# A change to a kernel

A Trainium2 kernel in raw Bass. Each change is traced through the code before it is run; then its result is given, and at the end why.

## The inputs

From the reference program:

~~~python
kernel_name = 'mk_perceiver_d4_seqx_r8_5e0c7f'
~~~

The reference program's inputs, by name, type and shape:

~~~text
x: float32 [128, 32, 128]
ctx_2048: float32 [128, 257, 256]
mask_BxS2_if0: int32 [128, 257]
L0_xattn_W_in: float32 [128, 128]
L0_xattn_b_in: float32 [128]
L0_xattn_g_res: float32 [128]
L0_xattn_g_init: float32 [256]
L0_attn_Wq: float32 [128, 128]
L0_attn_Wk: float32 [128, 32]
L0_attn_Wv: float32 [128, 32]
L0_attn_Wo: float32 [128, 128]
L0_ffn_w_q: float32 [128, 2048]
L0_ffn_bn_gamma: float32 [2048]
L0_ffn_bn_beta: float32 [2048]
L0_ffn_keys: float32 [8, 32, 2, 128]
L0_ffn_down_embed: float32 [1024, 128]
L0_ffn_up_embed: float32 [1024, 128]
L1_xattn_w_qkv: float32 [384, 128]
L1_xattn_w_proj: float32 [128, 128]
L1_xattn_b_proj: float32 [128]
L1_attn_W_in: float32 [128, 512]
L1_attn_conv_w: float32 [256, 1, 4]
L1_attn_W_x: float32 [256, 32]
L1_attn_W_dt: float32 [16, 256]
L1_attn_b_dt: float32 [256]
L1_attn_W_Bp: float32 [16, 256]
L1_attn_D_param: float32 [256]
L1_attn_W_out: float32 [256, 128]
L1_ffn_W_fc: float32 [512, 128]
L1_ffn_ln_w: float32 [512]
L1_ffn_ln_b: float32 [512]
L1_ffn_W_proj: float32 [128, 512]
L2_xattn_Wq: float32 [128, 1024]
L2_xattn_Wkv: float32 [256, 2048]
L2_xattn_null_kv: float32 [2, 64]
L2_xattn_Wout: float32 [1024, 128]
L2_xattn_ln_scale: float32 [128]
L2_xattn_ln_bias: float32 [128]
L2_attn_Wq: float32 [128, 128]
L2_attn_bq: float32 [128]
L2_attn_Wk: float32 [128, 128]
L2_attn_bk: float32 [128]
L2_attn_Wv: float32 [128, 128]
L2_attn_bv: float32 [128]
L2_attn_temperature: float32 [16, 1, 1]
L2_ffn_w1: float32 [512, 128]
L2_ffn_b1: float32 [512]
L2_ffn_w2: float32 [128, 512]
L2_ffn_b2: float32 [128]
L3_xattn_W_in: float32 [128, 128]
L3_xattn_b_in: float32 [128]
L3_xattn_g_res: float32 [128]
L3_xattn_g_init: float32 [256]
L3_attn_Wf: float32 [128, 1, 1]
L3_attn_Wi: float32 [128, 1, 1]
L3_attn_Wh: float32 [128, 1, 1]
L3_ffn_W_lin: float32 [128, 128]
L3_ffn_b_lin: float32 [128]
L3_ffn_gate_w: float32 [8, 128]
L3_ffn_left: float32 [8, 128, 4]
L3_ffn_right: float32 [8, 4, 128]
~~~

## The kernel

This version passes the check below. Parts that the changes do not touch are left out, as marked.

~~~python
from contextlib import ExitStack
import concourse.bass as bass
import numpy as np
from concourse import mybir
F32 = mybir.dt.float32
BF16 = mybir.dt.bfloat16
I32 = mybir.dt.int32
U32 = mybir.dt.uint32
ALU = mybir.AluOpType
ACT = mybir.ActivationFunctionType
X = mybir.AxisListType.X
XY = mybir.AxisListType.XY
ds = bass.ds
B, SEQ, D = 128, 32, 128
CTX, CD = 257, 256
P = 128
BT = P // SEQ
TILES = B * SEQ // P
HEADS = 16
G = 4
# ... lines 21 to 41 left out
    scale = 1.0 / np.sqrt(hd)
# ... lines 43 to 46 left out
    lag = np.where((k >= j) & (k // SEQ == j // SEQ), k - j, 0)
# ... lines 48 to 52 left out
        self.nc, self.dram, self.sems = nc, dram, []
# ... lines 54 to 60 left out
        self.psum = ctx.enter_context(nc.psum_tensor("psum", [P, 8, 512], F32))
    def c(self, name):
        return self.const[:, CONST_AT[name]:CONST_AT[name] + CONST_WIDTHS[name]]
    def sem(self, name):
        handle = self.nc.alloc_semaphore(name=name)
        self.sems.append(handle)
        return handle
# ... lines 68 to 72 left out
    def __init__(self, core, stage, name, S, bank, transposed=True, rms=False, pack=1):
        nc = core.nc
        self.core, self.nc, self.S, self.bank, self.rms, self.pack = core, nc, S, bank, rms, pack
        sb = lambda n, w: stage.enter_context(nc.sbuf_tensor(f"{name}_front_{n}_sb", [P, S, w], F32))
# ... lines 77 to 79 left out
            self.xnT = sb("xnT", P)
        self.moments, self.rstd_done, self.normed, self.turned, self.xnT_done = (
            core.sem(f"{name}_front_{n}") for n in ("moments", "rstd_done", "normed", "turned", "xnT_done"))
    def streams(self, only):
        return range(self.S) if only is None else range(only, only + 1)
    def dve_moments(self, dve, n, only=None):
        dve.drain()
        for s in self.streams(only):
            self.nc.vector.bn_stats(self.stats[:, s, :], self.core.x[:, ds(n + s, 1), :])
        dve.drain()
        for s in self.streams(only):
            self.nc.vector.bn_aggr(self.mv[:, s, :], self.stats[:, s, :]).then_inc(self.moments, 1)
    def pool_rstd(self, pool, n, only=None):
        streams = self.streams(only)
        lo, hi, count = streams[0], streams[-1] + 1, len(streams)
        var = self.mv[:, lo:hi, 1:2]
        column = lambda k: self.var[:, lo:hi, k:k + 1]
        spread_s = lambda t: t[:, :].rearrange("p (s a) -> p s a", a=1).to_broadcast([P, count, 1])
        eps, half = spread_s(self.core.eps), spread_s(self.core.half)
        pool.wait_ge(self.moments, n + hi)
        self.nc.gpsimd.tensor_tensor(column(0), var, eps, ALU.add)
        if self.rms:
            pool.drain()
            self.nc.gpsimd.tensor_tensor(column(1), column(0), eps, ALU.mult)
            pool.drain()
            self.nc.gpsimd.tensor_tensor(column(0), column(1), var, ALU.add)
        pool.drain()
        self.nc.gpsimd.tensor_tensor(self.rstd[:, lo:hi, :], column(0), half, ALU.pow).then_inc(self.rstd_done, count)
    def dve_normalise(self, dve, n, only=None):
        for s in self.streams(only):
            dve.wait_ge(self.rstd_done, n + s + 1)
            self.nc.vector.tensor_scalar(self.xn[:, s, :], self.core.x[:, ds(n + s, 1), :], self.mv[:, s, 0:1],
                                         self.rstd[:, s, :], ALU.subtract, ALU.mult).then_inc(self.normed, 1)
    def pe_transpose(self, pe, n, only=None):
        for s in self.streams(only):
            pe.wait_ge(self.normed, n + s + 1)
            self.nc.tensor.transpose(self.bank(s)[:, 0:P], self.xn[:, s, :],
                                     self.core.c("ident")).then_inc(self.turned, 1)
    def act_copy(self, act, n, only=None):
# ... lines 119 to 123 left out
def load(eng, items, sem):
    for dst, src in items:
        eng.dma_start(dst, src).then_inc(sem, 16)
    return 16 * len(items)
def add_to_x(core, t, update):
    return core.nc.vector.tensor_tensor(core.x[:, ds(t, 1), :], core.x[:, ds(t, 1), :], update, ALU.add)
def over_steps(eng, steps, step):
    with eng.Fori(0, steps - 1) as it:
        step(it, True)
    step(steps - 1, False)
# ... lines 134 to 143 left out
    nc, dram = core.nc, core.dram
    LOADS = 4
    with ExitStack() as st:
        sb = lambda n, shape, dt=F32: st.enter_context(nc.sbuf_tensor(f"start_{n}", shape, dt))
# ... lines 148 to 161 left out
        halves = sb("halves", [P, TILES])
# ... lines 163 to 259 left out
def depool_cross(core, name):
    nc, dram = core.nc, core.dram
    S, PACK = 8, 4
    with ExitStack() as st:
        sb = lambda n, shape, dt=F32: st.enter_context(nc.sbuf_tensor(f"{name}_{n}", shape, dt))
# ... lines 265 to 271 left out
        front = Front(core, st, name, S, lambda s: core.psum[:, s // PACK, s % PACK * P:s % PACK * P + P], rms=True,
                      pack=PACK)
        out = lambda u: core.psum[:, 2 + u, :].rearrange("p (s d) -> p s d", d=D)
        w_in, w_done, copied, patch_done, x_b_done, out_done, added = (core.sem(f"{name}_{n}") for n in (
            "w_in", "w_done", "copied", "patch_done", "x_b_done", "out_done", "added"))
        block = st.enter_context(nc.Block())
        U = S // PACK
# ... lines 279 to 288 left out
            def step(it, more):
                for u in range(U):
                    pool.wait_ge(out_done, it * U + u + 1)
                    nc.gpsimd.tensor_tensor(patch[:, 4 * u:4 * u + 4, :], core.ctx_n[:, ds(it * S + 4 * u, PACK), :], g4,
                                            ALU.mult).then_inc(patch_done, 1)
                for u in range(U):
                    pool.wait_ge(added, it * U + u + 1)
                    nc.gpsimd.tensor_tensor(x_b[:, 4 * u:4 * u + 4, :], core.x[:, ds(it * S + 4 * u, PACK), :], b4,
                                            ALU.add).then_inc(x_b_done, 1)
                if more:
                    front.pool_rstd(pool, (it + 1) * S)
# ... lines 300 to 312 left out
            def step(it, more):
                if more:
                    front.dve_moments(dve, (it + 1) * S)
                    dve.wait_ge(front.turned, (it + 1) * S)
                    front.dve_normalise(dve, (it + 1) * S)
                for u in range(U):
                    dve.wait_ge(out_done, (it + 1) * U + u + 1)
                    x = core.x[:, ds(it * S + 4 * u, PACK), :]
                    dve.wait_ge(x_b_done, it * U + u + 1)
                    nc.vector.tensor_tensor(x, x_b[:, 4 * u:4 * u + 4, :], out(u), ALU.add).then_inc(added, 1)
# ... lines 323 to 347 left out
    nc, dram = core.nc, core.dram
    W = 4
    with ExitStack() as st:
        sb = lambda n, shape, dt=F32: st.enter_context(nc.sbuf_tensor(f"{name}_{n}", shape, dt))
# ... lines 352 to 366 left out
        front = Front(core, st, name, W, bank_a)
# ... lines 368 to 389 left out
            def step(t, j, live):
                if live(3):
                    normalise(t - 3, (j - 3) % W)
                if live(-1):
                    front.pool_rstd(pool, t + 1 - (j + 1) % W, only=(j + 1) % W)
                if live(1):
                    mask(t - 1, (j - 1) % W)
# ... lines 397 to 400 left out
            def turn_copy(t, s):
                act.wait_ge(turned, t + 1)
                nc.scalar.copy(probT[:, s, :, :], bank_a(s).rearrange("p (b w) -> p b w", b=BT)).then_inc(probT_done, 1)
# ... lines 404 to 413 left out
            def step(t, j, live):
                if live(0):
                    front.act_copy(act, t - j, only=j)
                if live(3):
                    turn_copy(t - 3, (j - 3) % W)
                if live(0):
                    v_copy(t, j)
                if live(3):
                    mix_copy(t - 3, (j - 3) % W)
                if live(2):
                    exp(t - 2, (j - 2) % W)
# ... lines 425 to 475 left out
            def project(t, s):
                pe.wait_ge(front.xnT_done, t + 1)
                for f in range(4):
                    nc.tensor.matmul(bank_b(s)[:, f * P:(f + 1) * P], w_qk[:, f, :], front.xnT[:, s, :], start=True, stop=True)
                for b in range(BT):
                    for g in range(G):
                        last = nc.tensor.matmul(bank_a(s)[32 * g:32 * g + 32, b * 32:(b + 1) * 32],
                                                front.xnT[:, s, b * 32:(b + 1) * 32], w_v[:, g, :], start=True, stop=True)
                last.then_inc(projected, 1)
# ... lines 485 to 490 left out
            def turn(t, s):
                pe.wait_ge(normal, t + 1)
                for b in range(BT):
                    last = nc.tensor.transpose(bank_a(s)[:, b * P:(b + 1) * P],
                                               prob[:, s, b * G:(b + 1) * G, :].rearrange("p g k -> p (g k)"), core.c("ident"))
                last.then_inc(turned, 1)
# ... lines 497 to 508 left out
            def step(t, j, live):
                if live(0):
                    if live(4):
                        pe.wait_ge(added, t - 3)
                    front.pe_transpose(pe, t - j, only=j)
                if live(3):
                    turn(t - 3, (j - 3) % W)
                if live(0):
                    project(t, j)
                if live(3):
                    mix(t - 3, (j - 3) % W)
                    out(t - 3, (j - 3) % W)
                if live(1):
                    score(t - 1, (j - 1) % W)
            pe.wait_ge(w_in, 16 * (2 + G))
            pipelined(pe, W, -1, 4, step)
def product_key_experts(core, name):
    nc, dram = core.nc, core.dram
    H, K, TOP, KG = 8, 32, 8, 16
    E = K * K
    with ExitStack() as outer:
        keep = lambda n, shape, dt=F32: outer.enter_context(nc.sbuf_tensor(f"{name}_{n}", shape, dt))
# ... lines 531 to 536 left out
        S, RING = 2, 4
        sb = keep
# ... lines 539 to 545 left out
        bias = sb("bias", [P, S, H])
# ... lines 547 to 558 left out
        front = Front(core, outer, f"{name}2", S, lambda s: core.psum[:, 7, 0:P])
# ... lines 560 to 635 left out
        def _(dve):
# ... lines 637 to 641 left out
            def tops(s, groups):
                for g in groups:
                    ins = nc.vector.max(top[:, s, g, :], sims[:, s, g, :])
# ... lines 645 to 760 left out
def query_keys(core, name, w_sim, b_sim, down, up, experts_in):
    nc, dram = core.nc, core.dram
    S, KG, K = 4, 16, 32
    TOKENS = B * SEQ
    with ExitStack() as st:
        sb = lambda n, shape, dt=F32: st.enter_context(nc.sbuf_tensor(f"{name}_keys_{n}", shape, dt))
# ... lines 767 to 780 left out
        halves = sb("halves", [P, KG])
        front = Front(core, st, f"{name}1", S, None, transposed=False)
# ... lines 783 to 803 left out
        def _(dve):
# ... lines 805 to 818 left out
            for k in range(4):
                ins = nc.vector.tensor_tensor(spread_w[:, k * 512:(k + 1) * 512], w_q[:, k * 512:(k + 1) * 512],
# ... lines 821 to 871 left out
def context_attention(core, name):
    nc, dram = core.nc, core.dram
    KEYS = CTX + SEQ
    scale = 8 ** -0.5
    with ExitStack() as outer:
        keep = lambda n, shape, dt=F32: outer.enter_context(nc.sbuf_tensor(f"{name}_{n}", shape, dt))
# ... lines 878 to 883 left out
        w_in, v_sent = core.sem(f"{name}_w_in"), core.sem(f"{name}_v_sent")
# ... lines 885 to 987 left out
        def _(act):
            def exps(t, b):
                for g in range(G):
                    act.wait_ge(maxed, (t * BT + b) * G + g + 1)
                    ins = nc.scalar.activation(prob[:, b % 2, g, :], scores(g), ACT.Exp, bias=nmax[:, b % 2, g:g + 1],
                                               accum_out=total[:, b % 2, g:g + 1])
                ins.then_inc(exped, 1)
            def tile(t, before, last):
                for b in range(BT):
# ... lines 997 to 1001 left out
                    nc.scalar.copy(endT[:, b % 2, :, :], turned_end).then_inc(end_copied, 1)
            act.wait_ge(zeroed, 1)
# ... lines 1004 to 1043 left out
        def _(pe):
            def score(t, b):
                pe.wait_ge(k_in[b], (t + 1) * 16)
                pe.wait_ge(prepared, t * BT + b + 1)
                for g in range(G):
                    rows = slice(32 * g, 32 * g + 32)
                    ins = nc.tensor.matmul(scores(g), q_bd[rows, b % 2, :, :].rearrange("p j w -> p (j w)"),
                                           k_all[rows, b, :], start=True, stop=True)
                ins.then_inc(scored, 1)
            def turn(t, b):
                n = t * BT + b
                turns = lambda k: [nc.tensor.transpose(turned_bank(k)[:, g, :], prob[:, b % 2, g, k * P:(k + 1) * P],
                                                       core.c("ident")) for g in range(G)][-1]
                pe.wait_ge(copied1, n + 1)
                turns(1).then_inc(turned1, 1)
                pe.wait_ge(copied0, n + 1)
                turns(0).then_inc(turned0, 1)
                pe.wait_ge(end_copied, n + 1)
                pe.wait_ge(ended, n + 1)
                for s in range(2):
                    ins = nc.tensor.transpose(turned_end[:, s, :],
                                              end[:, b % 2, 2 * s:2 * s + 2, :].rearrange("p g k -> p (g k)"), core.c("ident"))
                ins.then_inc(turned_tail, 1)
            def project(t):
                nc.tensor.matmul(OUT, attnT[:, :], w_proj[:, :], start=True, stop=False)
                nc.tensor.matmul(OUT, core.ones[0:1, :], b_proj[:, :], start=False, stop=True).then_inc(out_done, 1)
            def mix_values(t, b, before):
# ... lines 1071 to 1086 left out
                for g in range(G):
                    ins = nc.tensor.matmul(mix(g), v_end[:, g % 2, b, g // 2, :], endT[:, b % 2, g // 2, :],
                                           start=False, stop=True)
                ins.then_inc(mixed, 1)
# ... lines 1091 to 1100 left out
            pe.sem_inc(scored, BT)
            pe.sem_inc(spread_out, 2)
            pe.sem_inc(mixed, 2)
            for done in (copied0, copied1, end_copied):
                pe.sem_inc(done, 1)
# ... lines 1106 to 1111 left out
def own_qkv(core, name, qT, kT, v, v_rows, v_sent, scale, w_in, w_proj, b_proj):
    nc, dram = core.nc, core.dram
    S, U = 8, 2
    with ExitStack() as st:
        w = st.enter_context(nc.sbuf_tensor(f"{name}_w", [D, 3 * D], F32))
        front = Front(core, st, name, S, lambda s: core.psum[:, s // 4, s % 4 * P:s % 4 * P + P], pack=4)
        made, q_done, kv_done = (core.sem(f"{name}_own_{n}") for n in ("made", "q_done", "kv_done"))
# ... lines 1119 to 1133 left out
        def _(act):
            with act.Fori(0, TILES // S) as it:
                front.act_copy(act, it * S)
                for u in range(U):
                    act.wait_ge(made, it * U + u + 1)
                    nc.scalar.activation(qT[:, ds(it * S + 4 * u, 4), :], tiles(core.psum[:, 2 + u, :]), ACT.Copy,
                                         scale=scale).then_inc(q_done, 1)
# ... lines 1141 to 1149 left out
        @block.tensor
        def _(pe):
            pe.wait_ge(w_in, 48)
            pe.sem_inc(q_done, U)
            with pe.Fori(0, TILES // S) as it:
                front.pe_transpose(pe, it * S)
                for u in range(U):
                    xnT = front.xnT[:, 4 * u:4 * u + 4, :].rearrange("p s w -> p (s w)")
                    pe.wait_ge(front.xnT_done, it * S + 4 * u + 4)
                    pe.wait_ge(q_done, it * U + u + 1)
                    nc.tensor.matmul(core.psum[:, 2 + u, :], w[:, 0:D], xnT, start=True, stop=True)
                    nc.tensor.matmul(core.psum[:, 4 + u, :], w[:, D:2 * D], xnT, start=True, stop=True)
                    for s in range(4):
                        last = nc.tensor.matmul(core.psum[:, 6 + u, s * P:(s + 1) * P], front.xnT[:, 4 * u + s, :],
                                                w[:, 2 * D:3 * D], start=True, stop=True)
# ... lines 1165 to 1343 stand in the diff
    C = H // P
    with ExitStack() as st:
        sb = lambda n, shape, dt=F32: st.enter_context(nc.sbuf_tensor(f"{name}_{n}", shape, dt))
        w_fc = sb("w_fc", [D, H])
        w_proj = sb("w_proj", [P, C, D])
        ln_w = sb("ln_w", [P, C])
        ln_b = sb("ln_b", [P, C])
        row = sb("row", [1, D])
        mass = sb("mass", [P, 2])
        limit = sb("limit", [P, 2, 2])
        low = sb("low", [P, H])
        h = sb("h", [P, S, H])
        hT = sb("hT", [P, S, C, P])
        h_stats, h_mv = sb("h_stats", [P, S, 6]), sb("h_mv", [P, S, 2])
        h_var, h_rstd = sb("h_var", [P, S, 1]), sb("h_rstd", [P, S, 1])
        bank_a = lambda s: core.psum[:, 2 * s, :]
        bank_b = lambda s: core.psum[:, 2 * s + 1, :]
        front = Front(core, st, name, S, bank_a)
        (w_in, masses, summed, w_done, row_made, row_done, wide, gelued, h_moments, h_rstd_done, h_normed, turned,
         hT_done, out_done, added) = (core.sem(f"{name}_{n}") for n in (
# ... lines 1364 to 1371 left out
        def _(pool):
            def step(it, more):
                n = it * S
                for s in range(S):
                    pool.wait_ge(h_moments, n + s + 1)
                    nc.gpsimd.tensor_tensor(h_var[:, s, :], h_mv[:, s, 1:2], core.eps[:, :], ALU.add)
                pool.drain()
                for s in range(S):
                    nc.gpsimd.tensor_tensor(h_rstd[:, s, :], h_var[:, s, :], core.half[:, :],
                                            ALU.pow).then_inc(h_rstd_done, 1)
                if more:
                    front.pool_rstd(pool, n + S)
# ... lines 1384 to 1386 left out
        def _(act):
            act.wait_ge(row_made, 1)
            nc.scalar.copy(row[:, :], core.psum[0:1, 6, 0:D]).then_inc(row_done, 1)
            with act.Fori(0, TILES // S) as it:
# ... lines 1391 to 1395 left out
                for s in range(S):
                    act.wait_ge(turned, n + s + 1)
                    nc.scalar.copy(hT[:, s, :, :], bank_a(s).rearrange("p (c w) -> p c w", c=C)).then_inc(hT_done, 1)
        @block.vector
        def _(dve):
# ... lines 1401 to 1420 left out
            def step(it, more):
                n = it * S
                for s in range(S):
                    dve.wait_ge(gelued, n + s + 1)
                    nc.vector.bn_stats(h_stats[:, s, :], h[:, s, :])
                dve.drain()
                for s in range(S):
                    nc.vector.bn_aggr(h_mv[:, s, :], h_stats[:, s, :]).then_inc(h_moments, 1)
                for s in range(S):
                    dve.wait_ge(h_rstd_done, n + s + 1)
                    nc.vector.tensor_scalar(h[:, s, :], h[:, s, :], h_mv[:, s, 0:1], h_rstd[:, s, :], ALU.subtract,
                                            ALU.mult).then_inc(h_normed, 1)
                if more:
                    front.dve_moments(dve, n + S)
                    front.dve_normalise(dve, n + S)
                for s in range(S):
                    dve.wait_ge(out_done, n + s + 1)
                    add_to_x(core, n + s, bank_b(s)[:, 0:D]).then_inc(added, 1)
# ... lines 1439 to 1442 left out
        def _(pe):
# ... lines 1444 to 1451 left out
            pe.sem_inc(added, S)
            pe.wait_ge(row_done, 1)
            with pe.Fori(0, TILES // S) as it:
                n = it * S
                front.pe_transpose(pe, n)
                for s in range(S):
                    pe.wait_ge(added, n + s + 1)
                    pe.wait_ge(front.xnT_done, n + s + 1)
                    nc.tensor.matmul(bank_b(s), front.xnT[:, s, :], w_fc[:, :], start=True, stop=True).then_inc(wide, 1)
                for s in range(S):
# ... lines 1462 to 1465 left out
                    last.then_inc(turned, 1)
# ... lines 1467 to 1472 left out
def wide_context_attention(core, name):
    with ExitStack() as outer:
        keep = lambda n, shape, dt=F32: outer.enter_context(core.nc.sbuf_tensor(f"{name}_{n}", shape, dt))
# ... lines 1476 to 1479 left out
        xnT = keep("xnT", [D, TILES, P])
# ... lines 1481 to 1485 left out
def fold_weights(core, name, m_h, u_h, w_null, v_null, last_rows):
    nc, dram = core.nc, core.dram
    F = 64
    with ExitStack() as st:
        sb = lambda n, shape, dt=F32: st.enter_context(nc.sbuf_tensor(f"{name}_{n}", shape, dt))
# ... lines 1491 to 1494 left out
        rows = sb("rows", [B, HEADS, D])
        rows_made, rows_done, rows_out = (core.sem(f"{name}_{n}") for n in ("rows_made", "rows_done", "rows_out"))
        qk_in, vo_in, diag_done, m_made, m_out, u_made, u_out, null_made = (core.sem(f"{name}_{n}") for n in (
# ... lines 1498 to 1569 left out
def transposed_tokens(core, name, xnT, w_null, null_tok):
    nc = core.nc
    S, U = 8, 2
    with ExitStack() as st:
        front = Front(core, st, name, S, lambda s: core.psum[:, s // 4, s % 4 * P:s % 4 * P + P], transposed=False, pack=4)
# ... lines 1575 to 1606 left out
def wide_attention(core, name, st, m_h, u_h, v_null, last_rows, xnT, null_tok):
    nc, dram = core.nc, core.dram
# ... lines 1609 to 1612 left out
    sb = lambda n, shape, dt=F32: st.enter_context(nc.sbuf_tensor(f"{name}_{n}", shape, dt))
# ... lines 1614 to 1636 left out
     lastT_done, mixed, mix_out, tail_in, out_done, z_copied, z_done, z_used) = (core.sem(f"{name}_{n}") for n in (
         "ln_in", "zeroed", "q_made", "q_out", "null_first", "null_rest", "scored", "maxed", "exped",
         "scaled", "turned", "probT_done", "lastT_done", "mixed", "mix_out", "tail_in", "out_done", "z_copied",
         "z_done", "z_used"))
# ... lines 1641 to 1722 left out
    def _(act):
        def exps(t, u):
            s = u % 2
            act.wait_ge(maxed, t * UNITS + u + 1)
            for g in range(2):
                ins = nc.scalar.activation(prob[:, s, g, :], scores(s)[:, g, :], ACT.Exp,
                                           bias=nmax[:, s, g:g + 1], accum_out=total[:, s, g:g + 1])
# ... lines 1730 to 1879 left out
def folded_attention(core, name):
    nc, dram = core.nc, core.dram
    S = 4
    CH = S * BT
    with ExitStack() as st:
        sb = lambda n, shape, dt=F32: st.enter_context(nc.sbuf_tensor(f"{name}_{n}", shape, dt))
# ... lines 1886 to 1889 left out
        bias = sb("bias", [P, 3 * D])
# ... lines 1891 to 1893 left out
        rows = sb("rows", [P, 2, 3, CH, SEQ])
# ... lines 1895 to 1905 left out
        front = Front(core, st, name, S, bank_a)
# ... lines 1907 to 1935 left out
                def step(it, more):
                    if more:
                        front.dve_moments(dve, (it + 1) * S)
                        dve.wait_ge(front.turned, (it + 1) * S)
                        front.dve_normalise(dve, (it + 1) * S)
                    for s in range(S):
                        dve.wait_ge(projected, it * S + s + 1)
                        nc.vector.tensor_tensor(qkv[:, ds(it * S + s, 1), :, :].rearrange("p t f d -> p (t f d)"),
                                                bank_b(s)[:, 0:3 * D], bias[:, :], ALU.add).then_inc(qkv_done, 1)
# ... lines 1945 to 2069 left out
def quantised_ffn(core, name):
    nc, dram = core.nc, core.dram
    S, H = 4, 512
    C = H // P
    ROUND = 1.5 * 2.0 ** 23
    with ExitStack() as st:
        sb = lambda n, shape, dt=F32: st.enter_context(nc.sbuf_tensor(f"{name}_{n}", shape, dt))
# ... lines 2077 to 2093 left out
        scale = sb("scale", [P, 2])
# ... lines 2095 to 2098 left out
        front = Front(core, st, name, S, bank_a, transposed=False)
# ... lines 2100 to 2120 left out
        def _(act):
            with act.Fori(0, TILES // S) as it:
# ... lines 2123 to 2126 left out
                for s in range(S):
                    act.wait_ge(wide, n + s + 1)
                    nc.scalar.activation(h[:, ds(n + s, 1), :], bank_b(s), ACT.Gelu,
                                         scale=scale[:, 0:1]).then_inc(gelued, 1)
# ... lines 2131 to 2256 left out
def min_gru(core, name):
    nc, dram = core.nc, core.dram
    S, U = 8, 2
    N = S // U * P
    with ExitStack() as st:
        sb = lambda n, shape, dt=F32: st.enter_context(nc.sbuf_tensor(f"{name}_{n}", shape, dt))
        w = sb("w", [D, 3])
        neg = sb("neg", [D, 3])
        soft = sb("soft", [P, U, 2, N])
# ... lines 2266 to 2272 left out
        bank = lambda s: core.psum[:, s // 4, s % 4 * P:s % 4 * P + P]
        front = Front(core, st, name, S, bank, pack=4)
        unit = lambda u: front.xnT[:, u * 4:u * 4 + 4, :].rearrange("p s w -> p (s w)")
        (w_in, signed, softs, diffs, gates, states, out_done) = (core.sem(f"{name}_{n}") for n in (
            "w_in", "signed", "softs", "diffs", "gates", "states", "out_done"))
# ... lines 2278 to 2307 left out
        def _(dve):
            dve.wait_ge(w_in, 16)
            nc.vector.tensor_scalar(neg[:, :], w[:, :], -1.0, None, ALU.mult)
            def step(it, more):
# ... lines 2312 to 2356 left out
def lora_experts(core, name):
    nc, dram = core.nc, core.dram
    S, E, R = 4, 8, 4
    with ExitStack() as st:
        sb = lambda n, shape, dt=F32: st.enter_context(nc.sbuf_tensor(f"{name}_{n}", shape, dt))
# ... lines 2362 to 2365 left out
        gate = sb("gate", [P, S, E])
# ... lines 2367 to 2375 left out
        front = Front(core, st, name, S, bank_a)
        (w_in, gated, shifted, exped, weighted, turned, narrowT_done, out_done) = (core.sem(f"{name}_{n}") for n in (
# ... lines 2378 to 2388 left out
        def _(act):
            with act.Fori(0, TILES // S) as it:
# ... lines 2391 to 2396 left out
                for s in range(S):
                    act.wait_ge(turned, n + s + 1)
                    nc.scalar.copy(narrowT[:, s, :], bank_a(s)[0:E * R, 0:P]).then_inc(narrowT_done, 1)
        @block.vector
        def _(dve):
            def step(it, more):
# ... lines 2403 to 2448 left out
        def _(pe):
            pe.wait_ge(w_in, 64)
            with pe.Fori(0, TILES // S) as it:
                n = it * S
                front.pe_transpose(pe, n)
                for s in range(S):
                    pe.wait_ge(front.xnT_done, n + s + 1)
                    nc.tensor.matmul(bank_a(s)[:, P:P + E + E * R], front.xnT[:, s, :], w_gate[:, :], start=True,
                                     stop=True).then_inc(gated, 1)
                for s in range(S):
                    pe.wait_ge(weighted, n + s + 1)
                    nc.tensor.transpose(bank_a(s)[0:E * R, 0:P],
                                        narrow[:, s, :, :].rearrange("p e r -> p (e r)"),
                                        core.c("ident")).then_inc(turned, 1)
# ... lines 2463 to 2468 left out
def finish(core):
    nc = core.nc
    stored = core.sem("stored")
# ... lines 2472 to 2478 left out
        core = Core(nc, dram, ctx)
# ... lines 2480 to 2499 left out
def layouts(v):
# ... lines 2501 to 2513 left out
    a["L0_ffn_w_q"] = v["L0_ffn_w_q"]
    a["L0_ffn_w_q_T"] = v["L0_ffn_w_q"].T.reshape(16, P, D).transpose(1, 0, 2)
    a["L0_ffn_keys"] = v["L0_ffn_keys"].transpose(3, 2, 0, 1).reshape(P, 16, 32)
    a["L0_ffn_gamma"] = v["L0_ffn_bn_gamma"].reshape(16, P).T
    a["L0_ffn_beta"] = v["L0_ffn_bn_beta"].reshape(16, P).T
    a["L0_ffn_down_T"] = v["L0_ffn_down_embed"].T
    a["L0_ffn_up"] = v["L0_ffn_up_embed"].reshape(8, P, D).transpose(1, 0, 2)
    a["ctx_T"] = v["ctx_2048"].transpose(0, 2, 1)
    qk_rows, v_by_half = np.split(v["L1_xattn_w_qkv"], [2 * D])
    a["L1_xattn_w_qkv_T"] = np.concatenate([qk_rows, v_by_half.reshape(2, 2, 32, D).transpose(1, 0, 2, 3).reshape(D, D)]).T
    a["L1_xattn_w_proj_T"] = v["L1_xattn_w_proj"].T
    a["L1_xattn_b_proj"] = v["L1_xattn_b_proj"].reshape(1, D)
    halves = lambda t: t.reshape(2, P, -1).transpose(1, 0, 2)
    a["L1_attn_W_in"] = v["L1_attn_W_in"].reshape(D, 4, P)
    a["L1_attn_W_x"] = halves(v["L1_attn_W_x"])
# ... lines 2529 to 2535 stand in the diff
    a["L1_ffn_W_proj_T"] = v["L1_ffn_W_proj"].T.reshape(4, P, D).transpose(1, 0, 2)
    a["L1_ffn_ln_w"] = v["L1_ffn_ln_w"].reshape(4, P).T
    a["L1_ffn_ln_b"] = v["L1_ffn_ln_b"].reshape(4, P).T
    F = 64
    heads = lambda w: w.reshape(-1, HEADS, F).transpose(2, 1, 0)
    a["L2_xattn_WqT"] = heads(v["L2_xattn_Wq"])
    a["L2_xattn_WkT"] = heads(v["L2_xattn_Wkv"][:, 0:HEADS * F])
    a["L2_xattn_WvT"] = heads(v["L2_xattn_Wkv"][:, HEADS * F:])
    a["L2_xattn_Wo"] = v["L2_xattn_Wout"].reshape(HEADS, F, D).transpose(1, 0, 2)
    a["L2_xattn_null_kv_T"] = v["L2_xattn_null_kv"].T
    a["L2_xattn_ln_scale"] = v["L2_xattn_ln_scale"].reshape(1, D)
    a["L2_xattn_ln_bias"] = v["L2_xattn_ln_bias"].reshape(1, D)
    a["L2_xattn_ctx_last_T"] = v["ctx_2048"][:, CTX - 1, :].T.reshape(2, P, B).transpose(1, 0, 2)
    a["L2_attn_Wqkv"] = np.concatenate([v[f"L2_attn_W{f}"] for f in "qkv"], axis=1)
# ... lines 2550 to 2567 left out
    dram = {k: nc.dram_tensor(f"{k}_dram", a.shape, mybir.dt.from_np(a.dtype), kind="ExternalInput").ap()
            for k, a in arrays.items()}
# ... lines 2570 to 2573 left out
~~~

## The check

Each version is built for the chip and then run in the instruction-level simulator with its race detector on. The run must end, and the outputs must be finite and agree with the reference within bounds. A version can fail by a data race, a semaphore race, a deadlock, NaN or inf, wrong values, a read of memory that it has not written, or a refusal by the build. The simulator fills memory that was never written with NaN and refuses most reads of bytes that still belong to an earlier tile.

## Change 1, to the kernel above

~~~diff
--- before.py
+++ after.py
@@ -1165,179 +1165,209 @@
                     last.then_inc(made, 1)
 def gated_scan(core, name):
     nc, dram = core.nc, core.dram
-    V, W, C, N = 2, 4, 2, 512
-    S = V * W
-    R = 16
+    W, C, N, R = 4, 2, 512, 16
+    STEPS = TILES // W
+    TAPS = 4
+    TOP = 1.0
     with ExitStack() as st:
         sb = lambda n, shape, dt=F32: st.enter_context(nc.sbuf_tensor(f"{name}_{n}", shape, dt))
         w_in = sb("w_in", [D, 2 * C, P])
-        w_x = sb("w_x", [P, C, 2 * R])
-        w_dt = sb("w_dt", [2 * R, C, P])
-        w_bp = sb("w_bp", [2 * R, C, P])
+        taps = sb("taps", [D, TAPS, C, P])
+        w_u = sb("w_u", [D, TAPS, C, P])
+        w_x = sb("w_x", [P, C, G, 2 * R])
+        w_low = sb("w_low", [P, P])
         w_out = sb("w_out", [P, C, D])
-        taps = sb("taps", [P, C, 4])
         b_dt = sb("b_dt", [P, C])
+        below = sb("below", [P, C])
         skip = sb("skip", [P, C])
-        conv = sb("conv", [P, V, C, N])
-        u = sb("u", [P, V, C, N])
-        z = sb("z", [P, V, C, N])
-        low = sb("low", [2 * R, V, N])
-        soft = sb("soft", [P, V, C, N])
-        dt = sb("dt", [P, V, C, N])
-        ub = sb("ub", [P, V, C, N])
-        y = sb("y", [P, V, C, N])
-        bank = lambda v, k: core.psum[:, 4 * v + k, :]
-        in_bank = (1, 2, 3, 0)
-        b_bank = (3, 0)
-        front = Front(core, st, name, S, lambda s: bank(s // W, 0)[:, s % W * P:(s % W + 1) * P], transposed=False)
-        xnT = sb("xnT", [D, V, N])
-        (wts_in, zeroed, in_done, conv_first, conv_done, u_done, low_made, low_done, dt_made, b_made, soft_done, y_done,
-         out_done) = (core.sem(f"{name}_{n}") for n in (
-             "wts_in", "zeroed", "in_done", "conv_first", "conv_done", "u_done", "low_made", "low_done", "dt_made",
-             "b_made", "soft_done", "y_done", "out_done"))
-        z_made, z_out, dt_read, added = (core.sem(f"{name}_{n}") for n in ("z_made", "z_out", "dt_read", "added"))
+        u = sb("u", [P, 3, C, N])
+        z = sb("z", [P, 3, C, N])
+        low = sb("low", [P, 2, N])
+        soft = sb("soft", [P, 2, C, N])
+        ub = sb("ub", [P, C, N])
+        y = sb("y", [P, 2, C, N])
+        xnT = sb("xnT", [D, 2, N])
+        x_bank, low_bank = core.psum[:, 0, :], core.psum[:, 1, :]
+        u_bank, z_bank, dt_bank = (lambda c, k=k: core.psum[:, k + c, :] for k in (2, 4, 6))
+        front = Front(core, st, name, W, lambda s: x_bank[:, s * P:(s + 1) * P], transposed=False)
+        (cleared, wts_in, scaled, u_made, u_done, z_made, z_done, low_made, low_done, dt_made, b_made, soft_in, soft_done,
+         ub_done, y_done, out_done, added) = (core.sem(f"{name}_{n}") for n in (
+             "cleared", "wts_in", "scaled", "u_made", "u_done", "z_made", "z_done", "low_made", "low_done", "dt_made",
+             "b_made", "soft_in", "soft_done", "ub_done", "y_done", "out_done", "added"))
         block = st.enter_context(nc.Block())
         seqs = lambda t: t.rearrange("p (b t) -> p b t", t=SEQ)
-        STEPS = TILES // S
+        within = lambda t: 0 <= t < STEPS
         @block.sync
         def _(sp):
-            sp.wait_ge(zeroed, 1)
-            load(sp, [(w_in[:, :, :], dram[f"{name}_W_in"]), (w_x[:, :, :], dram[f"{name}_W_x"]),
-                      (w_dt[0:R, :, :], dram[f"{name}_W_dt"]), (w_bp[R:2 * R, :, :], dram[f"{name}_W_Bp"]),
-                      (w_out[:, :, :], dram[f"{name}_W_out"]), (taps[:, :, :], dram[f"{name}_conv_w"]),
+            load(sp, [(w_in[:, :, :], dram[f"{name}_W_in"]),
+                      (taps[:, :, :, :].rearrange("p a c w -> p (a c w)"), dram[f"{name}_taps"].to_broadcast([D, TAPS * C * P])),
+                      (w_out[:, :, :], dram[f"{name}_W_out"]),
                       (b_dt[:, :], dram[f"{name}_b_dt"]), (skip[:, :], dram[f"{name}_D_param"])], wts_in)
+            load(sp, [(w_x[:, :, g, :], dram[f"{name}_W_x"]) for g in range(G)], wts_in)
+            sp.wait_ge(cleared, 1)
+            for c in range(C):
+                load(sp, [(w_low[32 * c:32 * c + R, :], dram[f"{name}_W_dt"][:, c, :]),
+                          (w_low[64 + 32 * c + R:96 + 32 * c, :], dram[f"{name}_W_Bp"][:, c, :])], wts_in)
+        WEIGHTS = 16 * (5 + G + 2 * C)
         @block.gpsimd
         def _(pool):
-            nc.gpsimd.memset(w_dt[:, :, :], 0.0)
-            nc.gpsimd.memset(w_bp[:, :, :], 0.0).then_inc(zeroed, 1)
-            with pool.Fori(0, STEPS) as it:
-                front.pool_rstd(pool, it * S)
+            nc.gpsimd.memset(w_low[:, :], 0.0).then_inc(cleared, 1)
+            front.pool_rstd(pool, 0)
+            pool.wait_ge(wts_in, WEIGHTS)
+            for a in range(TAPS):
+                nc.gpsimd.tensor_tensor(w_u[:, a, :, :], w_in[:, 0:C, :], taps[:, a, :, :], ALU.mult)
+            nc.gpsimd.tensor_scalar(below[:, :], b_dt[:, :], -1.0, TOP, ALU.mult, ALU.add).then_inc(scaled, 1)
+            for t in range(1, STEPS):
+                front.pool_rstd(pool, t * W)
         @block.scalar
         def _(act):
-            act.wait_ge(wts_in, 128)
-            with act.Fori(0, STEPS) as it:
-                for v in range(V):
-                    act.wait_ge(front.turned, it * S + (v + 1) * W)
-                    nc.scalar.copy(xnT[:, v, :], bank(v, 0)).then_inc(front.xnT_done, 1)
-                n = it * V * C
-                for v in range(V):
-                    for c in range(C):
-                        act.wait_ge(in_done, n + v * C + c + 1)
-                        nc.scalar.activation(conv[:, v, c, :], bank(v, 1 + c), ACT.Copy,
-                                             scale=taps[:, c, 3:4]).then_inc(conv_first, 1)
-                for v in range(V):
-                    act.wait_ge(z_made, it * V + v + 1)
-                    for c in range(C):
-                        ins = nc.scalar.activation(z[:, v, c, :], bank(v, in_bank[C + c]), ACT.Silu)
-                    ins.then_inc(z_out, 1)
-                for v in range(V):
-                    for c in range(C):
-                        act.wait_ge(conv_done, n + v * C + c + 1)
-                        nc.scalar.activation(u[:, v, c, :], conv[:, v, c, :], ACT.Silu).then_inc(u_done, 1)
-                for v in range(V):
-                    act.wait_ge(low_made, it * V + v + 1)
-                    nc.scalar.copy(low[:, v, :], bank(v, 0)[0:2 * R, :]).then_inc(low_done, 1)
-                for v in range(V):
-                    for c in range(C):
-                        act.wait_ge(dt_read, n + v * C + c + 1)
-                        nc.scalar.activation(soft[:, v, c, :], bank(v, 1 + c), ACT.Abs, bias=b_dt[:, c:c + 1])
+            def turn_copy(t):
+                act.wait_ge(front.turned, (t + 1) * W)
+                nc.scalar.copy(xnT[:, t % 2, :], x_bank).then_inc(front.xnT_done, 1)
+            def low_copy(t):
+                act.wait_ge(low_made, t + 1)
+                nc.scalar.copy(low[:, t % 2, :], low_bank).then_inc(low_done, 1)
+            def shortfall(t):
+                if t >= 2:
+                    act.wait_ge(y_done, t - 1)
+                for c in range(C):
+                    act.wait_ge(dt_made, t * C + c + 1)
+                    nc.scalar.activation(soft[:, t % 2, c, :], dt_bank(c), ACT.Relu, scale=-1.0,
+                                         bias=below[:, c:c + 1]).then_inc(soft_in, 1)
+            def softplus(t):
+                both = soft[:, t % 2, :, :]
+                nc.scalar.activation(both, both, ACT.Exp, scale=-1.0, bias=TOP)
                 act.drain()
-                for v in range(V):
-                    nc.scalar.activation(soft[:, v, :, :], soft[:, v, :, :], ACT.Exp, scale=-1.0)
-                act.drain()
-                for v in range(V):
-                    nc.scalar.activation(soft[:, v, :, :], soft[:, v, :, :], ACT.Ln, bias=1.0).then_inc(soft_done, 1)
+                nc.scalar.activation(both, both, ACT.Ln, bias=1.0).then_inc(soft_done, 1)
+            def gates(t):
+                if t >= 3:
+                    act.wait_ge(y_done, t - 2)
+                for c in range(C):
+                    act.wait_ge(u_made, t * C + c + 1)
+                    nc.scalar.activation(u[:, t % 3, c, :], u_bank(c), ACT.Silu).then_inc(u_done, 1)
+                for c in range(C):
+                    act.wait_ge(z_made, t * C + c + 1)
+                    nc.scalar.activation(z[:, t % 3, c, :], z_bank(c), ACT.Silu).then_inc(z_done, 1)
+            act.wait_ge(scaled, 1)
+            for t in range(-1, STEPS + 2):
+                if within(t - 2):
+                    shortfall(t - 2)
+                if within(t - 1):
+                    low_copy(t - 1)
+                if within(t + 1):
+                    turn_copy(t + 1)
+                if within(t - 2):
+                    softplus(t - 2)
+                if within(t):
+                    gates(t)
         @block.vector
         def _(dve):
-            dve.wait_ge(wts_in, 128)
-            def step(it, more):
-                n = it * V * C
-                for v in range(V):
-                    for tap in range(3):
-                        lag = 3 - tap
-                        for c in range(C):
-                            if tap == 0:
-                                dve.wait_ge(conv_first, n + v * C + c + 1)
-                            nc.vector.scalar_tensor_tensor(
-                                seqs(conv[:, v, c, :])[:, :, lag:], seqs(bank(v, 1 + c))[:, :, 0:SEQ - lag],
-                                taps[:, c, tap:tap + 1], seqs(conv[:, v, c, :])[:, :, lag:], ALU.mult, ALU.add)
-                        dve.drain()
-                    dve.sem_inc(conv_done, C)
-                for v in range(V):
-                    for c in range(C):
-                        dve.wait_ge(dt_made, n + v * C + c + 1)
-                        nc.vector.tensor_scalar(dt[:, v, c, :], bank(v, 1 + c), b_dt[:, c:c + 1], 0.0,
-                                                ALU.add, ALU.max).then_inc(dt_read, 1)
-                    for c in range(C):
-                        dve.wait_ge(b_made, n + v * C + c + 1)
-                        nc.vector.tensor_tensor(ub[:, v, c, :], u[:, v, c, :], bank(v, b_bank[c]), ALU.mult)
-                    dve.drain()
-                if more:
-                    front.dve_moments(dve, (it + 1) * S)
-                    front.dve_normalise(dve, (it + 1) * S)
-                for v in range(V):
-                    dve.wait_ge(soft_done, it * V + v + 1)
-                    nc.vector.tensor_tensor(dt[:, v, :, :], dt[:, v, :, :], soft[:, v, :, :], ALU.add)
-                    dve.drain()
-                    nc.vector.tensor_scalar(dt[:, v, :, :], dt[:, v, :, :], 1e-4, 1.0, ALU.max, ALU.min)
-                    dve.drain()
-                    nc.vector.tensor_scalar(dt[:, v, :, :], dt[:, v, :, :], -1.0, 1.0, ALU.mult, ALU.add)
-                    dve.drain()
-                    nc.vector.memset(dt[:, v, :, :].rearrange("p c (b t) -> p (c b) t", t=SEQ)[:, :, 0:1], 0.0)
-                    dve.drain()
-                    for c in range(C):
-                        nc.vector.tensor_tensor_scan(y[:, v, c, :], dt[:, v, c, :], ub[:, v, c, :], 0.0, ALU.mult, ALU.add)
-                    dve.drain()
-                    for c in range(C):
-                        nc.vector.scalar_tensor_tensor(y[:, v, c, :], u[:, v, c, :], skip[:, c:c + 1], y[:, v, c, :],
-                                                       ALU.mult, ALU.add)
-                    dve.drain()
-                    nc.vector.tensor_tensor(y[:, v, :, :], y[:, v, :, :], z[:, v, :, :], ALU.mult).then_inc(y_done, 1)
-                for v in range(V):
-                    dve.wait_ge(out_done, it * V + v + 1)
-                    x = core.x[:, ds(it * S + v * W, W), :]
-                    nc.vector.tensor_tensor(x, x, bank(v, 3).rearrange("p (t w) -> p t w", w=D),
-                                            ALU.add).then_inc(added, 1)
+            def driven(t):
+                for c in range(C):
+                    dve.wait_ge(b_made, t * C + c + 1)
+                    ins = nc.vector.tensor_tensor(ub[:, c, :], u[:, t % 3, c, :], u_bank(c), ALU.mult)
+                    ins.then_inc(ub_done, 1)
+            def scan(t):
+                a, out = soft[:, t % 2, :, :], y[:, t % 2, :, :]
+                dve.wait_ge(soft_done, t + 1)
+                nc.vector.tensor_scalar(a, a, 1e-4, 1.0, ALU.max, ALU.min)
+                dve.drain()
+                nc.vector.tensor_scalar(a, a, -1.0, 1.0, ALU.mult, ALU.add)
+                dve.drain()
+                nc.vector.memset(a.rearrange("p c (b t) -> p (c b) t", t=SEQ)[:, :, 0:1], 0.0)
+                dve.drain()
+                for c in range(C):
+                    nc.vector.tensor_tensor_scan(out[:, c, :], a[:, c, :], ub[:, c, :], 0.0, ALU.mult, ALU.add)
+                dve.drain()
+                for c in range(C):
+                    nc.vector.scalar_tensor_tensor(out[:, c, :], u[:, t % 3, c, :], skip[:, c:c + 1], out[:, c, :],
+                                                   ALU.mult, ALU.add)
+                dve.drain()
+                dve.wait_ge(z_done, (t + 1) * C)
+                nc.vector.tensor_tensor(out, out, z[:, t % 3, :, :], ALU.mult).then_inc(y_done, 1)
+            def add(t):
+                dve.wait_ge(out_done, t + 1)
+                x = core.x[:, t * W:(t + 1) * W, :]
+                nc.vector.tensor_tensor(x, x, x_bank.rearrange("p (t w) -> p t w", w=D), ALU.add).then_inc(added, 1)
             front.dve_moments(dve, 0)
             front.dve_normalise(dve, 0)
-            over_steps(dve, STEPS, step)
+            dve.wait_ge(wts_in, WEIGHTS)
+            for t in range(-1, STEPS + 4):
+                if within(t - 4):
+                    add(t - 4)
+                if within(t - 2):
+                    driven(t - 2)
+                if within(t + 2):
+                    front.dve_moments(dve, (t + 2) * W)
+                    dve.wait_ge(front.turned, (t + 2) * W)
+                    front.dve_normalise(dve, (t + 2) * W)
+                if within(t - 2):
+                    scan(t - 2)
         @block.tensor
         def _(pe):
-            pe.wait_ge(wts_in, 128)
-            pe.sem_inc(added, V)
-            with pe.Fori(0, STEPS) as it:
-                n = it * V * C
-                front.pe_transpose(pe, it * S)
-                for v in range(V):
-                    pe.wait_ge(added, it * V + v + 1)
-                    pe.wait_ge(front.xnT_done, it * V + v + 1)
-                    for m in range(2 * C):
-                        ins = nc.tensor.matmul(bank(v, in_bank[m]), w_in[:, m, :], xnT[:, v, :], start=True, stop=True)
-                        if m < C:
-                            ins.then_inc(in_done, 1)
-                    ins.then_inc(z_made, 1)
-                for v in range(V):
-                    pe.wait_ge(z_out, it * V + v + 1)
-                    pe.wait_ge(u_done, n + v * C + C)
+            def reduce(t):
+                pe.wait_ge(u_done, (t + 1) * C)
+                for c in range(C):
+                    last = nc.tensor.matmul(low_bank, w_x[:, c, :, :].rearrange("p g r -> p (g r)"), u[:, t % 3, c, :],
+                                            start=(c == 0), stop=(c == C - 1))
+                last.then_inc(low_made, 1)
+            def turn(t):
+                if t >= 1:
+                    pe.wait_ge(front.xnT_done, t)
+                if t >= 5:
+                    pe.wait_ge(added, t - 4)
+                front.pe_transpose(pe, t * W)
+            def convolve(t):
+                pe.wait_ge(front.xnT_done, t + 1)
+                if t >= 2:
+                    pe.wait_ge(ub_done, (t - 1) * C)
+                for c in range(C):
+                    for lag in range(TAPS):
+                        last = nc.tensor.matmul(seqs(u_bank(c))[:, :, lag:], w_u[:, TAPS - 1 - lag, c, :],
+                                                seqs(xnT[:, t % 2, :])[:, :, 0:SEQ - lag], start=(lag == 0),
+                                                stop=(lag == TAPS - 1))
+                    last.then_inc(u_made, 1)
+            def gate(t):
+                for c in range(C):
+                    nc.tensor.matmul(z_bank(c), w_in[:, C + c, :], xnT[:, t % 2, :], start=True, stop=True).then_inc(z_made, 1)
+            def widen(t):
+                pe.wait_ge(low_done, t + 1)
+                if t >= 1:
+                    pe.wait_ge(soft_in, t * C)
+                if t + 1 < STEPS:
+                    pe.wait_ge(u_done, (t + 2) * C)
+                for c in range(C):
+                    rows = slice(32 * c, 32 * c + 32)
+                    nc.tensor.matmul(dt_bank(c), w_low[rows, :], low[rows, t % 2, :], start=True, stop=True).then_inc(dt_made, 1)
+                for c in range(C):
+                    rows = slice(64 + 32 * c, 96 + 32 * c)
+                    nc.tensor.matmul(u_bank(c), w_low[rows, :], low[rows, t % 2, :], start=True, stop=True).then_inc(b_made, 1)
+            def project(t):
+                pe.wait_ge(y_done, t + 1)
+                for k in range(W):
                     for c in range(C):
-                        last = nc.tensor.matmul(bank(v, 0)[0:2 * R, :], w_x[:, c, :], u[:, v, c, :], start=(c == 0),
-                                                stop=(c == C - 1))
-                    last.then_inc(low_made, 1)
-                for v in range(V):
-                    pe.wait_ge(low_done, it * V + v + 1)
-                    for c in range(C):
-                        nc.tensor.matmul(bank(v, 1 + c), w_dt[:, c, :], low[:, v, :], start=True,
-                                         stop=True).then_inc(dt_made, 1)
-                    for c in range(C):
-                        nc.tensor.matmul(bank(v, b_bank[c]), w_bp[:, c, :], low[:, v, :], start=True,
-                                         stop=True).then_inc(b_made, 1)
-                for v in range(V):
-                    pe.wait_ge(y_done, it * V + v + 1)
-                    for t in range(W):
-                        for c in range(C):
-                            last = nc.tensor.matmul(bank(v, 3)[:, t * P:(t + 1) * P], y[:, v, c, t * P:(t + 1) * P],
-                                                    w_out[:, c, :], start=(c == 0), stop=(c == C - 1))
-                    last.then_inc(out_done, 1)
+                        last = nc.tensor.matmul(x_bank[:, k * P:(k + 1) * P], y[:, t % 2, c, k * P:(k + 1) * P],
+                                                w_out[:, c, :], start=(c == 0), stop=(c == C - 1))
+                last.then_inc(out_done, 1)
+            pe.wait_ge(wts_in, WEIGHTS)
+            pe.wait_ge(scaled, 1)
+            for t in range(-1, STEPS + 3):
+                if within(t - 1):
+                    reduce(t - 1)
+                if within(t + 1):
+                    turn(t + 1)
+                if within(t):
+                    convolve(t)
+                if within(t - 3):
+                    if t + 1 < STEPS:
+                        pe.wait_ge(front.xnT_done, t + 2)
+                    project(t - 3)
+                if within(t):
+                    if t >= 1:
+                        pe.wait_ge(z_done, t * C)
+                    gate(t)
+                if within(t - 1):
+                    widen(t - 1)
 def ternary_ffn(core, name):
     nc, dram = core.nc, core.dram
     S, H = 4, 512
@@ -2529,7 +2559,7 @@
     a["L1_attn_W_dt"] = v["L1_attn_W_dt"].reshape(16, 2, P)
     a["L1_attn_W_Bp"] = v["L1_attn_W_Bp"].reshape(16, 2, P)
     a["L1_attn_W_out"] = halves(v["L1_attn_W_out"])
-    a["L1_attn_conv_w"] = halves(v["L1_attn_conv_w"].reshape(2 * P, 4))
+    a["L1_attn_taps"] = v["L1_attn_conv_w"].reshape(2 * P, 4).T.reshape(1, 4 * 2 * P)
     a["L1_attn_b_dt"] = v["L1_attn_b_dt"].reshape(2, P).T
     a["L1_attn_D_param"] = v["L1_attn_D_param"].reshape(2, P).T
     a["L1_ffn_W_fc_T"] = v["L1_ffn_W_fc"].T
~~~

### Trace

1. Hunks in order.
- Sizes: `W, C, N, R = 4, 2, 512, 16`, and `STEPS = TILES // W`. TILES = 128·32/128 = 32, so STEPS = 8.
- Weights: `taps`, `w_u`, replicated `w_x`, packed `w_low` and `below` replace `w_dt`, `w_bp` and small `taps`.
- Buffers: `u`, `z` have three slots; `low`, `soft`, `y`, `xnT` two; `ub` one; `conv` and `dt` go.
- PSUM: `x_bank` 0, `low_bank` 1, `u_bank` 2-3, `z_bank` 4-5, `dt_bank` 6-7.
- All five queues are rewritten as skewed unrolled loops, with a new semaphore set.
- Layout: `L1_attn_conv_w` becomes `L1_attn_taps`, shape [1, 1024].

2. Loads. The count is five in the first call, G = 4 copies of `w_x`, and four into `w_low` after `cleared`: 13 DMAs, and `WEIGHTS = 16 * (5 + G + 2 * C)` = 16·13 = 208. Only the full total is waited on. The `w_low` memset finishes before its loads, so rows left zero are written. `w_u` and `below` come from Pool in order, the last carrying `scaled`; PE waits on it, ACT too. Space shrinks: the seven 8 KiB arrays `conv`..`y` are replaced by less.

3. Arithmetic. `low` has four copies of 32 rows. Rows 32c..32c+15 of `w_low` hold W_dt, and rows 64+32c+16 onward hold W_Bp, matching the low and high halves of each copy. `below` = 1 − b, Relu gives max(0, 1 − b − x), and Exp(1 − that) = exp(min(x+b, 1)). Ln(1+·) is softplus below the cap; softplus(1) ≈ 1.31 exceeds the clamp of 1.0, so the cap does not show. Convolution lag L uses tap 3−L, with start at lag 0 over the whole bank. The values agree.

4. Can the queues stall? First trips: DVE normalises tile group 0 and PE at t=−1 runs `turn(0)`; ACT copies. At t=1 `widen(0)` waits `u_done` ≥ 4, given by `gates(1)`, which needs `convolve(1)`, issued earlier on PE. At t=2 `convolve(2)` waits `ub_done` ≥ 2 from `driven(0)`, whose `b_made` came from `widen(0)` at t=1. At t=3 `project(0)` waits `y_done` ≥ 1; `scan(0)` is in DVE's t=2. At t=4 `turn(5)` waits `added` ≥ 1, and `add(0)` opens DVE's t=4. No cycle appears.

5. SBUF slots. `gates(t)` waits `y_done` ≥ t−2, so `scan(t-3)` has finished with `u` and `z`. `shortfall(t)` waits `y_done` ≥ t−1, freeing `soft`. `scan(t)` writes `y[t%2]` after `add(t-2)` waited `out_done` ≥ t−1, so `project(t-2)` has read it. `xnT` is overwritten by `turn_copy(t+1)` after transposes that follow `gate(t-1)` in PE order, and matmuls complete in program order. `xn` is guarded by `dve.wait_ge(front.turned, (t + 2) * W)`.

6. `x_bank`, middle trips. Does `project` overwrite a bank that `add` still reads? At PE step t the order is `turn(t+1)`, `convolve(t)`, `project(t-3)`. At t=5, `turn(6)` runs `pe.wait_ge(added, t - 4)` with argument 6: `added` ≥ 2, so adds 0 and 1 are done; `project(1)` was the preceding one. `project(2)` is then safe, and its `front.xnT_done` ≥ 7 wait protects the copy of the transposes. At t=6, `turn(7)` waits `added` ≥ 3, covering `project(3)`.

7. `x_bank`, tail. At t=7 `within(t + 1)` is false, so no `turn` and no `added` wait. `project(4)` must follow `add(3)`. `convolve(7)` precedes it and waits `ub_done` ≥ 12, that is `driven(5)`, which DVE issues at its t=7 after `add(3)`. VectorE is a strict FIFO in the Trainium skill's TensorE page, so this one holds by that route.

8. At t=8 there is neither `turn` nor `convolve`. PE after `project(4)` does:
- `gate(7)`, waiting `z_done` ≥ 14 (ACT `gates(6)`);
- `widen(6)`, waiting `low_done` ≥ 7, `soft_in` ≥ 12, `u_done` ≥ 16, all from ACT's t=7;
- `reduce(7)`, waiting `u_done` ≥ 16;
- `project(5)`, waiting `y_done` ≥ 6.

The sixth `y_done` comes from `scan(5)`, the end of DVE's t=7. `add(4)` is the first item of DVE's t=8, after that increment. ACT's t=7 items wait on at most `y_done` ≥ 5, so they add no order. Nothing PE waits on lies after `add(4)`. So `add(4)` reads bank 0 (`x_bank.rearrange(...)`) while `project(5)` may write bank 0 with start set, and `y_done` reaching 6 releases both sides: DVE goes straight to `add(4)` once `out_done` ≥ 5. The `added` semaphore is not waited on again after `turn(7)`. `project(6)` against `add(5)` and `project(7)` against `add(6)` have the same gap.

9. `u_bank`, same tail. In middle trips `widen(t)` overwrites `u_bank` after `u_done` ≥ (t+2)·C, and `convolve(t+1)` earlier waited for `driven(t-1)`. For `widen(7)` at PE t=8, `t + 1 < STEPS` is false and `convolve(8)` does not exist. It waits `low_done` ≥ 8 and `soft_in` ≥ 14 only, both from ACT; `shortfall(6)` needs `dt_made` and `y_done` ≥ 5. The B product of group 6, written by `widen(6)`, is read by `driven(6)` in DVE's t=8, after `add(4)`. No wait puts `driven(6)` before `widen(7)`. This is a second unordered pair, on banks 2 and 3.

10. Remaining banks. `dt_bank` is guarded by `soft_in` ≥ t·C, `z_bank` by `z_done` ≥ t·C, and `low_bank` by the earlier `low_done` wait in `widen`. These hold to the last trip.

11. Weighing. The build should succeed and the loops should run to the tail without a stall. There two PSUM reuses lack an ordering wait: `project(5)` over `add(4)` in bank 0, and `widen(7)` over `driven(6)` in banks 2-3. The PSUM page says a TensorE write and a VectorE read of one bank at once is a collision, not arbitrated. Wrong values could follow, but the detector should report the unordered accesses first. The forecast is a data race.

Verdict before the run: it fails with a data race (chance of passing: 6 in 100).

### Result

The version failed with a data race.

~~~text
RaceCondition: Single-core race (core 0)
READ(L1_attn_soft) without proper synchronization with prior op WRITE(L1_attn_soft) which is Activation instruction #1889, but this READ is only synchronized with Activation instructions through #1886.
Prior Instruction I-6141 : ACT Activation wait:S[L1_attn_dt_made]>=1 out=[dt.float32@L1_attn_soft_set:[[2048, 128], [1, 512]]] in=[dt.float32@psum_set+3072:[[4096, 128], [1, 512]], dt.float32@L1_attn_below_set:[[2, 128], [1, 1]], -1, 0] func=ActivationFunctionType.Relu  update:S[L1_attn_soft_in]++1
Current Instruction I-6148 : ACT Activation out=[dt.float32@L1_attn_soft_set:[[2048, 128], [1, 1024]]] in=[dt.float32@L1_attn_soft_set:[[2048, 128], [1, 1024]], 1, -1, 0] func=ActivationFunctionType.Exp 
~~~

## Trying a fix

`softplus(0)`'s Exp (I-6148) reads `L1_attn_soft`, which Activation #1889 (I-6141, `shortfall(0)`'s Relu for c = 0, from bank 6 at offset 3072) wrote; the Exp is ordered only through Activation #1886. Between them ACT runs the second Relu, `low_copy(1)` and `turn_copy(3)`; no drain stands there, and queue order is no completion order. The new `softplus` drains only between Exp and Ln. A repair needs `act.drain()` before the Exp: one line covers both Relus of every trip, and `soft_in` keeps its use for PE. Steps 8 and 9 found two further unordered reuses: `project(5)` to `project(7)` over the previous `add`, and `widen(7)` over `driven(6)`. `project(t)` gets a wait for `added` ≥ t, `widen(t)` one for `ub_done` ≥ t·C.

~~~diff
--- before.py
+++ after.py
@@ -1237,4 +1237,5 @@
             def softplus(t):
                 both = soft[:, t % 2, :, :]
+                act.drain()
                 nc.scalar.activation(both, both, ACT.Exp, scale=-1.0, bias=TOP)
                 act.drain()
@@ -1335,4 +1336,5 @@
                 if t >= 1:
                     pe.wait_ge(soft_in, t * C)
+                    pe.wait_ge(ub_done, t * C)
                 if t + 1 < STEPS:
                     pe.wait_ge(u_done, (t + 2) * C)
@@ -1345,4 +1347,6 @@
             def project(t):
                 pe.wait_ge(y_done, t + 1)
+                if t >= 1:
+                    pe.wait_ge(added, t)
                 for k in range(W):
                     for c in range(C):
~~~

The drain completes both Relus before the Exp. `add(t-1)` needs only `project(t-1)`, and `driven(t-1)` only `widen(t-1)` and the add before it, all issued earlier on PE, so the new waits close no cycle. Their counts, one per add and two per `driven`, match, and no space is added. The remaining risk is another fault after trip 2, where the first run stopped, or in the values; the slot counts recounted for `u`, `z`, `y`, `low` and `xnT` speak against it. Chance of passing: 86 in 100.

The patched version passed the check.

The pass confirms the three hunks together on the simulator; the patched version was not run on a chip. No run tests a hunk alone, so the tail waits are not proven needed. The patch cures the fault. The drain holds Exp behind both copies as well as the Relus. In the tail, projections now wait for the previous add, and `widen(7)` waits for `driven(6)`. The forecast's "needs only `project(t-1)`" is false: DVE order puts `scan(t)` before `add(t-1)`, which `project(t)`'s `y_done` wait already covers. Its "only `widen(t-1)` and the add before it" is false too: `scan(t-2)` stands before `driven(t-1)`. That closes no cycle: up to t = 6 `convolve(t+1)` already waits for `driven(t-1)`, and before `widen(7)` `project(5)` already waits for `scan(5)`.

## Why change 1 failed

Queue order alone does not synchronise a write with a later read on ScalarE: the message decides that. The old kernel had `act.drain()` between Abs and Exp. The Trainium skill's PSUM page says drain waits for the engine to go fully idle. Chip harm is unclear: its VectorE page measured stale ScalarE results only for an accumulator used as the next `scale`. At group 7 neither copy separates Relu and Exp; not run.

The trace in hindsight. The forecast was right, but by a wrong cause: the reported pair was never examined. Steps 8 and 9, on bank 0 and banks 2 and 3, decided it. Step 5 checked `soft` across slots through `y_done`, not Relu to Exp within one group. Step 11 is false: "the loops should run to the tail without a stall" and "the detector should report the unordered accesses first"; the failure came at group 0, ScalarE's t = 2, on `soft`. Steps 8 and 9 recount correctly from the code, and no run shows their tail races. Step 1 overstates "All five queues are rewritten as skewed unrolled loops": the sync queue only issues loads, and Pool's loop has no skew. The patched version closes both tail gaps, with `pe.wait_ge(added, t)` (5 before `project(5)`) and `pe.wait_ge(ub_done, t * C)` (14 before `widen(7)`).

To carry over. When a rewrite splits a chain of in-place activations into separate functions, check that each read of a buffer written earlier on the same engine still has, between the write and the read, a drain or a wait on a semaphore that shows the write complete, as well as checking reuse between engines.
